# A change to a kernel

A Trainium2 kernel in Tile for eight cores. Each change is traced through the code before it is run; then its result is given, and at the end why.

## The inputs

From the reference program:

~~~python
kernel_name = 'mk_adaln_d1_jaxref_r8_93625d'
~~~

The reference program's inputs, by name, type and shape, before any split over the cores:

~~~text
L0_attn_x: bfloat16 [4, 512, 512]
L0_attn_wq_a: bfloat16 [128, 512]
L0_attn_q_a_ln_w: bfloat16 [128]
L0_attn_wq_b: bfloat16 [4096, 128]
L0_attn_wkv_a: bfloat16 [96, 512]
L0_attn_kv_a_ln_w: bfloat16 [32]
L0_attn_wkv_b: bfloat16 [6144, 32]
L0_attn_wo: bfloat16 [512, 4096]
L0_ffn_w_gate: bfloat16 [1376, 512]
L0_ffn_w_up: bfloat16 [1376, 512]
L0_ffn_w_down: bfloat16 [512, 1376]
L0_c: bfloat16 [4, 512]
L0_wmod: bfloat16 [512, 3072]
~~~

## The kernel

This version passes the check below.

~~~python
import contextlib
import math
import ml_dtypes
import numpy as np
import concourse.bass as bass
import concourse.tile as tile
from concourse import mybir
BF = mybir.dt.bfloat16
F32 = mybir.dt.float32
F16 = mybir.dt.float16
ALU = mybir.AluOpType
AF = mybir.ActivationFunctionType
AX = mybir.AxisListType
P = 128
NCORES = 8
GROUPS = [list(range(8))]
BATCH = ("core_a", "core_b")
ALL = ("core_a", "core_b", "hbm")
SCALE = 128 ** -0.5 * (0.1 * math.log(128.0) + 1.0) ** 2
NEG = -1e30
NI = 1376
IC = 172
def input_shard_spec():
    return {
        "L0_attn_x": (BATCH, None, None),
        "L0_wmod": (None, ALL),
        "L0_attn_wq_b": (ALL, None),
        "L0_attn_wkv_b": (ALL, None),
        "L0_attn_wo": (None, ALL),
        "L0_ffn_w_gate": (ALL, None),
        "L0_ffn_w_up": (ALL, None),
        "L0_ffn_w_down": (ALL, None),
    }
def _slots(p):
    return [3 - p, p, 1 - p, 2 - 2 * p]
def _tables():
    dim, base, factor = 64, 10000.0, 128.0
    def corr(r):
        return dim * math.log(1024 / (r * 2 * math.pi)) / (2 * math.log(base))
    low = max(math.floor(corr(32.0)), 0)
    high = min(math.ceil(corr(1.0)), dim - 1)
    hi = high + 0.001 if low == high else float(high)
    ramp = np.clip((np.arange(dim // 2, dtype=np.float32) - low) / (hi - low), 0.0, 1.0)
    keep = 1.0 - ramp
    extra = 1.0 / base ** (np.arange(0, dim, 2, dtype=np.float32) / dim)
    inv = extra / factor * (1.0 - keep) + extra * keep
    f = np.outer(np.arange(512, dtype=np.float32), inv)
    cos, sin = np.cos(f).astype(np.float32), np.sin(f).astype(np.float32)
    tk = np.zeros((2, P, 4, 2, 32), np.float32)
    tq = np.zeros((2, P, 2, 256), np.float32)
    for p in range(2):
        for s, t in enumerate(_slots(p)):
            tk[p, :, s, 0] = cos[t * P:(t + 1) * P]
            tk[p, :, s, 1] = sin[t * P:(t + 1) * P]
            if s < 2:
                c = np.repeat(cos[t * P:(t + 1) * P].T, 4, axis=0)
                d = np.repeat(sin[t * P:(t + 1) * P].T, 4, axis=0)
                tq[p, :, 0, s * P:(s + 1) * P] = c
                tq[p, :, 1, s * P:(s + 1) * P] = d
    cst = np.zeros((P, 448), np.float32)
    cst[:, 0:128] = np.eye(P)
    q, k = np.arange(P)[:, None], np.arange(P)[None, :]
    cst[:, 128:256] = np.where(k <= q, 0.0, NEG)
    cst[:, 320:448] = np.where(k <= q, 0.0, NEG).T
    for i in range(32):
        cst[64 + 2 * i, 256 + i] = 1.0
        cst[64 + 2 * i + 1, 256 + 32 + i] = 1.0
    bf = ml_dtypes.bfloat16
    return (tk.reshape(2 * P, 256), tq.astype(np.float16).reshape(2 * P, 512), cst.astype(bf),
            np.eye(P, dtype=np.float16))
def kernel(tc: tile.TileContext, ins: dict, outs: list) -> None:
    nc = tc.nc
    out = outs[0]
    x, c, wmod = ins["L0_attn_x"], ins["L0_c"], ins["L0_wmod"]
    wqa, wkva = ins["L0_attn_wq_a"], ins["L0_attn_wkv_a"]
    wqb, wkvb, wo = ins["L0_attn_wq_b"], ins["L0_attn_wkv_b"], ins["L0_attn_wo"]
    wg, wu, wd = ins["L0_ffn_w_gate"], ins["L0_ffn_w_up"], ins["L0_ffn_w_down"]
    tk_np, tq_np, cst_np, idh_np = _tables()
    tk_d = nc.inline_tensor(tk_np, name="tabk")
    tq_d = nc.inline_tensor(tq_np, name="tabq")
    cst_d = nc.inline_tensor(cst_np, name="tabc")
    idh_d = nc.inline_tensor(idh_np, name="tabi")
    pid = nc.partition_id()
    par = pid % 2
    batch = pid // 2
    with contextlib.ExitStack() as ctx:
        wp = ctx.enter_context(tc.sbuf_pool(name="w", bufs=1))
        work = ctx.enter_context(tc.sbuf_pool(name="work", bufs=3))
        pmm = ctx.enter_context(tc.psum_pool(name="pmm", bufs=3))
        pst = ctx.enter_context(tc.psum_pool(name="pst", bufs=3))
        pac = ctx.enter_context(tc.psum_pool(name="pac", bufs=2))
        def mm(shape, dt=F32):
            return pmm.tile(shape, dt, tag="mm", name="mm")
        def st(shape, dt=F32):
            return pst.tile(shape, dt, tag="st", name="st")
        def ac(shape, dt=F32):
            return pac.tile(shape, dt, tag="acc", name="acc")
        def W(shape, dt, name):
            return wp.tile(shape, dt, name=name)
        xs = W([P, 4, 512], BF, "xs")
        cst = W([P, 448], BF, "cst")
        idh = W([P, P], F16, "idh")
        wqkv = W([P, 2, 512], BF, "wqkv")
        c16 = W([16, P], BF, "c16")
        wmS = W([P, 4, 384], BF, "wmS")
        one = ctx.enter_context(tc.sbuf_pool(name="one", bufs=1))
        wq_sb = W([P, 4, 128], BF, "wq_sb")
        wk_sb = W([64, 4, 32], BF, "wk_sb")
        wv_sb = W([P, 4, 32], BF, "wv_sb")
        kvb = wkvb[:, :].rearrange("(h d) r -> d h r", d=192)
        tk = W([P, 4, 64], F32, "tk")
        tq = W([P, 2, 256], F16, "tq")
        qlwB = W([P, P], BF, "qlwB")
        kvw = W([P, 32], BF, "kvw")
        wo_sb = W([P, 4, 512], BF, "wo_sb")
        wgu = W([86, 2, 2, 512], BF, "wgu")
        wd_sb = W([64, NI], BF, "wd_sb")
        offs = [(3 - par), par, (1 - par), (2 - par * 2)]
        warm = W([P, 1], F32, "warm")
        nc.vector.memset(warm[:], 0.0)
        nc.scalar.activation(warm[:], warm[:], AF.Exp)
        nc.sync.dma_start(out=c16[:], in_=c[:, :].rearrange("b (k p) -> (b k) p", p=P))
        nc.sync.dma_start(out=wmS[:], in_=wmod[:, :].rearrange("(k p) n -> p k n", p=P))
        nc.scalar.dma_start(out=cst[:], in_=cst_d[:, :])
        nc.scalar.dma_start(out=wqkv[0:96, 1, :], in_=wkva[:, :])
        nc.scalar.dma_start(out=wqkv[:, 0, :], in_=wqa[:, :])
        for s in range(4):
            nc.sync.dma_start(out=xs[:, s, :], in_=x[0, bass.ds(offs[s] * P, P), :])
        nc.gpsimd.dma_start(out=idh[:], in_=idh_d[:, :])
        nc.sync.dma_start(out=wq_sb[:], in_=wqb[:, :].rearrange("(h d) q -> d h q", d=P))
        nc.sync.dma_start(out=wk_sb[:], in_=kvb[0:64])
        ident = cst[:, 0:128]
        maskn = cst[:, 128:256]
        maskT = cst[:, 320:448]
        ones32 = W([P, P], F32, "ones32")
        eps5 = W([P, 1], F32, "eps5")
        nc.vector.memset(eps5[:], 1e-5)
        asum = W([P, 4], F32, "asum")
        nc.vector.memset(asum[:], 0.0)
        td = W([P, 11, 64], F16, "td")
        nc.vector.memset(td[:, 10, :], 0.0)
        ones16 = W([P, P], F16, "ones16")
        n192 = W([P, 1], F32, "n192")
        nmx = [W([P, P], F16, f"nmx{i}") for i in range(2)]
        early = tc.manual_schedule(engines={mybir.EngineType.PE, mybir.EngineType.Pool, mybir.EngineType.DVE, mybir.EngineType.Activation, mybir.EngineType.SP})
        early.__enter__()
        cTp = ac([P, 16], BF)
        nc.tensor.transpose(cTp[:], c16[:], ident[0:16, 0:16])
        e = W([P, 16], F32, "silu_e")
        sg = W([P, 16], F32, "silu_g")
        nc.scalar.activation(e[:], cTp[:], AF.Exp, scale=-1.0)
        nc.vector.tensor_scalar(e[:], e[:], 1.0, None, ALU.add)
        nc.vector.reciprocal(sg[:], e[:])
        nc.vector.tensor_tensor(e[:], cTp[:], sg[:], ALU.mult)
        scH = W([P, 2, 4, 4], BF, "scH")
        scv = scH[:].rearrange("p h b k -> p h (b k)")
        nc.vector.tensor_copy(scv[:, 0], e[:])
        nc.vector.tensor_tensor(scv[:, 1], e[:], scv[:, 0], ALU.subtract)
        msnd = W([P, 3, 4], F32, "msnd")
        mlo = W([P, 3, 4], F32, "mlo")
        m_all = W([P, 8, 12], F32, "m_all")
        psm = ac([P, 3, 2, 4])
        for m in range(3):
            for k in range(4):
                nc.tensor.matmul(psm[:, m], wmS[:, k, P * m:P * (m + 1)], scH[:, :, :, k], start=(k == 0), stop=(k == 3))
        nc.vector.tensor_copy(mlo[:], psm[:, :, 1])
        nc.vector.tensor_tensor(msnd[:], psm[:, :, 0], mlo[:], ALU.add)
        with tc.collective(replica_groups=GROUPS, shared_outs=[m_all[:]], sems=1, stream="m") as cc:
            inc = cc.remote_dma_broadcast_einops(m_all[:], msnd[:].rearrange("p m b -> p (m b)"), remote_sem=cc.sems[0], repeat="R p f -> S p R f")
            cc.wait_inc(cc.sems[0], inc, acquire=[m_all[:]])
        nc.sync.dma_start(out=tk[:].rearrange("p a b -> p (a b)"), in_=tk_d[bass.ds(par * P, P), :])
        nc.sync.dma_start(out=tq[:].rearrange("p a b -> p (a b)"), in_=tq_d[bass.ds(par * P, P), :])
        nc.gpsimd.dma_start(out=qlwB[:], in_=ins["L0_attn_q_a_ln_w"][:].rearrange("(o r) -> o r", o=1).broadcast_to([P, P]))
        nc.gpsimd.dma_start(out=kvw[:], in_=ins["L0_attn_kv_a_ln_w"][:].rearrange("(o r) -> o r", o=1).broadcast_to([P, 32]))
        nc.gpsimd.dma_start(out=wv_sb[:], in_=kvb[64:192])
        nc.gpsimd.dma_start(out=wo_sb[:], in_=wo[:, :].rearrange("(b p) n -> p b n", p=P))
        wT = W([P, 4, 224], BF, "wT")
        ps = mm([P, 4, 96], BF)
        for k in range(4):
            nc.tensor.transpose(ps[:, k, :], wqkv[0:96, 1, P * k:P * (k + 1)], ident[0:96, 0:96])
        nc.scalar.activation(warm[:], sg[:, 0:1], AF.Sqrt)
        nc.scalar.copy(wT[:, :, 0:96], ps[:])
        ps = mm([P, 4, 128], BF)
        for k in range(4):
            nc.tensor.transpose(ps[:, k, :], wqkv[:, 0, P * k:P * (k + 1)], ident)
        nc.scalar.copy(wT[:, :, 96:224], ps[:])
        mv = W([P, 4, 2], F32, "mv")
        xT = W([P, 4, 512], BF, "xT")
        bss = [work.tile([P, 6], F32, tag=f"bs{s}", name="bs", bufs=1) for s in range(4)]
        def tok(s):
            ps = (mm, st)[s % 2]([P, 4, P], BF)
            for k in range(4):
                nc.tensor.transpose(ps[:, k, :], xs[:, s, P * k:P * (k + 1)], ident)
            nc.scalar.copy(xT[:, :, P * s:P * (s + 1)], ps[:])
        for s in range(4):
            nc.vector.bn_stats(bss[s][:], xs[:, s, :])
            tok(s)
        for s in range(4):
            nc.vector.bn_aggr(mv[:, s, :], bss[s][:])
        r1 = W([P, 4], F32, "r1")
        sd = W([P, 4], F32, "sd")
        nc.scalar.activation(sd[:], mv[:, :, 1], AF.Sqrt, bias=eps5[:])
        ep = W([P, 4], F32, "ep")
        nc.vector.tensor_scalar(ep[:], mv[:, :, 1], 1e-5, 1e-6, ALU.add, ALU.mult)
        stt = W([P, 4, 2], F16, "stt")
        nc.vector.tensor_copy(stt[:, :, 0], mv[:, :, 0])
        nc.vector.tensor_copy(stt[:, :, 1], sd[:])
        nc.vector.reciprocal(r1[:], sd[:])
        wcat = W([P, 3, 32, 4], F16, "wcat")
        ps = mm([P, 4, 32])
        ps2 = mm([P, 2, 4, 32])
        for h in range(4):
            nc.tensor.matmul(ps[:, h, :], wq_sb[0:64, h, :], wk_sb[:, h, :], start=True, stop=True)
        for h in range(4):
            nc.tensor.matmul(ps2[:, :, h, :], wq_sb[64:128, h, :], cst[64:128, 256:320], start=True, stop=True)
        nc.scalar.copy(wcat[:, 0].rearrange("p r h -> p h r"), ps[:])
        nc.vector.tensor_copy(wcat[:, 1:3].rearrange("p j r h -> p j h r"), ps2[:])
        wq_all = W([P, 8, 384], F16, "wq_all")
        with tc.collective(replica_groups=GROUPS, shared_outs=[wq_all[:]], sems=1) as cc:
            inc = cc.remote_dma_broadcast_einops(wq_all[:], wcat[:].rearrange("p j r h -> p (j r h)"), remote_sem=cc.sems[0], repeat="R p f -> S p R f")
            cc.wait_inc(cc.sems[0], inc, acquire=[wq_all[:]])
        nc.gpsimd.memset(ones32[:], 1.0)
        nc.gpsimd.memset(n192[:], -192.0)
        nc.gpsimd.memset(ones16[:], 1.0)
        for t in nmx:
            nc.gpsimd.memset(t[:], 0.0)
        nc.gpsimd.dma_start(out=wgu[:, 0], in_=wg[:, :].rearrange("(a p) n -> p a n", p=86))
        nc.gpsimd.dma_start(out=wgu[:, 1], in_=wu[:, :].rearrange("(a p) n -> p a n", p=86))
        nc.gpsimd.dma_start(out=wd_sb[:], in_=wd[:, :])
        m24 = W([P, 6, 4], F32, "m24")
        nc.vector.tensor_copy(m24[:].rearrange("p i k -> p (i k)").unsqueeze(2), m_all[:].rearrange("p r (m b) -> p (r m) b", b=4)[:, :, bass.ds(batch, 1)])
        ca = W([P, 4], F32, "ca")
        sca = W([P, 4, 2], F16, "sca")
        nc.vector.tensor_scalar(ca[:], m24[:, 1], 1.0, None, ALU.add)
        nc.vector.tensor_scalar(sca[:, :, 0], ca[:], -1.0, None, ALU.mult)
        nc.vector.tensor_copy(sca[:, :, 1], m24[:, 0])
        wS = W([P, 4, 224], F16, "wS")
        for k in range(4):
            nc.vector.tensor_scalar(wS[:, k, :], wT[:, k, :], ca[:, k:k + 1], None, ALU.mult)
        augT = W([2, 4, P], F16, "augT")
        ps = mm([2, 4, P], F16)
        for s in range(4):
            nc.tensor.transpose(ps[:, s, :], stt[:, s, :], idh[:])
        nc.scalar.copy(augT[:], ps[:])
        psq = st([P, 2, P])
        psk = st([P, 4, 96])
        augW = W([2, 224], F16, "augW")
        ps = mm([2, 224])
        for k in range(4):
            nc.tensor.matmul(ps[:], sca[:, k, :], wT[:, k, :], start=(k == 0), stop=(k == 3))
        nc.scalar.copy(augW[:], ps[:])
        qparts = [(psq[:, s, :], s, 96, 224) for s in range(2)]
        kparts = [(psk[:, s, :], s, 0, 96) for s in range(4)]
        for parts in (qparts, kparts):
            for dst, s, lo, hi in parts:
                for k in range(4):
                    nc.tensor.matmul(dst, xT[:, k, P * s:P * (s + 1)], wS[:, k, lo:hi], start=(k == 0 and s == 0), stop=False, skip_group_check=True)
            for dst, s, lo, hi in parts:
                nc.tensor.matmul(dst, augT[:, s, :], augW[:, lo:hi], start=False, stop=True, skip_group_check=True)
        nc.vector.tensor_tensor(tk[:], tk[:], r1[:].unsqueeze(2).to_broadcast([P, 4, 64]), ALU.mult)
        woT = W([P, 4, 512], BF, "woT")
        def prep_woT(h):
            ps = ac([P, 4, P], BF)
            for b in range(4):
                nc.tensor.transpose(ps[:, b, :], wo_sb[:, b, P * h:P * (h + 1)], ident)
            nc.scalar.copy(woT[:, h, :], ps[:].rearrange("p a b -> p (a b)"))
        junk = W([P, 3, P], F32, "junk")
        ss = W([P, 6], F32, "ss")
        rq = W([P, 2], F32, "rq")
        rk = W([P, 4], F32, "rk")
        jk4 = junk[:, 2].rearrange("p (s r) -> p s r", r=32)
        for s in range(2):
            nc.scalar.activation(junk[:, s], psq[:, s, :], AF.Square, accum_out=ss[:, s:s + 1])
        nc.vector.scalar_tensor_tensor(rq[:], ss[:, 0:2], 1.0 / 128, ep[:, 0:2], ALU.mult, ALU.add)
        nc.scalar.activation(rq[:], rq[:], AF.Sqrt)
        nc.scalar.activation(jk4, psk[:, :, 0:32], AF.Square)
        prep_woT(0)
        prep_woT(1)
        nc.vector.reciprocal(rq[:], rq[:])
        qn = W([P, 2, P], F16, "qn")
        qlT = W([P, 256], F16, "qlT")
        ps = mm([P, 2, P], F16)
        for s in range(2):
            nc.vector.scalar_tensor_tensor(qn[:, s, :], psq[:, s, :], rq[:, s:s + 1], qlwB[:], ALU.mult, ALU.mult)
            nc.tensor.transpose(ps[:, s, :], qn[:, s, :], idh[:])
        nc.vector.tensor_copy(qlT[:], ps[:].rearrange("p a b -> p (a b)"))
        nc.vector.tensor_reduce(ss[:, 2:6], jk4, AX.X, ALU.add)
        nc.vector.scalar_tensor_tensor(rk[:], ss[:, 2:6], 1.0 / 32, ep[:], ALU.mult, ALU.add)
        rs4 = W([P, 4], F32, "rs4")
        nc.scalar.activation(rs4[:], rk[:], AF.Sqrt)
        nc.vector.reciprocal(rk[:], rs4[:])
        kvaug = W([P, 4, 33], F16, "kvaug")
        kcat = W([P, 4, 97], F16, "kcat")
        tkv = tk[:].rearrange("p s (a f) -> p s a f", a=2)
        kpe = psk[:, :, 32:96].rearrange("p s (f t) -> p s f t", t=2)
        ra = W([P, 4, 4, 32], F32, "ra")
        KT = W([97, 4, P], F16, "KT")
        def keys_a():
            nc.vector.memset(kvaug[:, :, 32:33], 1.0)
            nc.vector.memset(kcat[:, :, 96:97], 1.0)
            nc.vector.tensor_tensor(ra[:, 0], kpe[:, :, :, 0], tkv[:, :, 0, :], ALU.mult)
            nc.vector.tensor_tensor(ra[:, 1], kpe[:, :, :, 1], tkv[:, :, 1, :], ALU.mult)
            nc.vector.tensor_tensor(ra[:, 2], kpe[:, :, :, 1], tkv[:, :, 0, :], ALU.mult)
            nc.vector.tensor_tensor(ra[:, 3], kpe[:, :, :, 0], tkv[:, :, 1, :], ALU.mult)
        def keys_b():
            for s in range(4):
                nc.vector.scalar_tensor_tensor(kvaug[:, s, 0:32], psk[:, s, 0:32], rk[:, s:s + 1], kvw[:], ALU.mult, ALU.mult)
            nc.vector.tensor_tensor(kcat[:, :, 32:64], ra[:, 0], ra[:, 1], ALU.subtract)
            nc.vector.tensor_tensor(kcat[:, :, 64:96], ra[:, 2], ra[:, 3], ALU.add)
            nc.vector.tensor_copy(kcat[:, :, 0:32], kvaug[:, :, 0:32])
        def keys_c():
            ps = mm([97, 4, P], F16)
            for s in range(4):
                nc.tensor.transpose(ps[:, s, :], kcat[:, s, :], idh[:])
            nc.scalar.copy(KT[:], ps[:])
        ga16 = W([P, 512], F16, "ga16")
        gb16 = W([P, 512], F16, "gb16")
        cb = W([P, 4], F32, "cb")
        sb_ = m24[:, 3]
        gab = W([P, 2, 4], F32, "gab")
        gm = W([P, 2, 4], F32, "gm")
        dg = W([P, 2, 4, P], F16, "dg")
        def gate_a():
            gv = m24[:].rearrange("p (a i) k -> p a i k", a=2)[:, :, 2, :]
            nc.vector.tensor_scalar(gm[:], gv, 0.0, 2.0, ALU.is_ge, ALU.mult)
            nc.vector.scalar_tensor_tensor(gab[:], gm[:], -1.0, gv, ALU.add, ALU.mult)
            nc.vector.tensor_scalar(gab[:], gab[:], 0.25, None, ALU.max)
            nc.vector.scalar_tensor_tensor(gab[:], gm[:], -1.0, gab[:], ALU.add, ALU.mult)
            nc.vector.tensor_scalar(cb[:], m24[:, 4], 1.0, None, ALU.add)
            for i in range(2):
                nc.gpsimd.tensor_tensor(dg[:, i], idh[:].unsqueeze(1).to_broadcast([P, 4, P]), gab[:, i].unsqueeze(2).to_broadcast([P, 4, P]), ALU.mult)
        def prep_sum(i):
            jk = one.tile([86, NI], BF, tag="g1", name="jk")
            n, f = (86, 1024) if i < 2 else (64, NI)
            src = wgu[:, i].rearrange("p a n -> p (a n)") if i < 2 else wd_sb[:]
            nc.scalar.activation(jk[0:n, 0:f], src, AF.Abs, accum_out=asum[0:n, i:i + 1])
        Q = wp.tile([P, 32, 256], F16, tag="Qo", name="Q")
        def qproj_a(g):
            p1 = st([P, 2, 256])
            for j in range(2):
                nc.tensor.matmul(p1[:, j, :], wq_all[:, g, P * (j + 1):P * (j + 2)], qlT[:], start=True, stop=True)
            ab = work.tile([P, 3, 256], F16, tag="ab", name="ab")
            nc.scalar.copy(ab[:, 0:2], p1[:])
            p2 = st([P, 256])
            nc.tensor.matmul(p2[:], wq_all[:, g, 0:P], qlT[:], start=True, stop=True)
            nc.scalar.copy(ab[:, 2], p2[:])
            return ab
        def qproj_b(g, ab):
            u = work.tile([P, 2, 256], F16, tag="u", name="u")
            v = work.tile([P, 2, 256], F16, tag="v", name="v")
            tqb = [tq[:, i, :].unsqueeze(1).to_broadcast([P, 2, 256]) for i in range(2)]
            eng = nc.vector if g < 2 else nc.gpsimd
            eng.tensor_tensor(u[:], ab[:, 0:2], tqb[0], ALU.mult)
            eng.tensor_tensor(v[:], ab[:, 0:2], tqb[1], ALU.mult)
            rp = work.tile([P, 2, 256], F16, tag="rp", name="rp")
            eng.tensor_tensor(rp[:, 0], u[:, 0], v[:, 1], ALU.subtract)
            eng.tensor_tensor(rp[:, 1], u[:, 1], v[:, 0], ALU.add)
            nc.sync.dma_start(out=Q[0:32, 4 * g:4 * g + 4, :], in_=ab[:, 2, :])
            return rp
        def qproj_c(g, rp):
            nc.sync.dma_start(out=Q[32:64, 4 * g:4 * g + 4, :], in_=rp[:, 0, :])
            nc.sync.dma_start(out=Q[64:96, 4 * g:4 * g + 4, :], in_=rp[:, 1, :])
        ab0 = qproj_a(0)
        keys_a()
        ab1 = qproj_a(1)
        qproj_c(0, qproj_b(0, ab0))
        keys_b()
        keys_c()
        prep_woT(2)
        prep_woT(3)
        qproj_c(1, qproj_b(1, ab1))
        ab2 = qproj_a(2)
        rp2 = qproj_b(2, ab2)
        gate_a()
        prep_sum(0)
        nc.scalar.activation(warm[:], rs4[:, 0:1], AF.Exp, scale=-1.0)
        O = W([P, 2, 32, 32], F16, "O")
        OT = W([P, 8, 256], F16, "OT")
        held = {}
        def s_items(g):
            nm = nmx[g % 2]
            nv = nm[:, 0:8].rearrange("p (h t) -> p h t", t=2)
            def one_head(h):
                ps = mm([P, 384])
                H = 4 * g + h
                nc.tensor.matmul(ps[:], Q[0:96, H, 0:P], KT[0:96, 0:3, :].rearrange("p a b -> p (a b)"), start=True, stop=False, skip_group_check=True)
                nc.tensor.matmul(ps[:, 0:P], ident, maskn, start=False, stop=True, skip_group_check=True)
                nc.vector.tensor_reduce(nv[:, h, 0:1], ps[:], AX.X, ALU.max, negate=True)
            def second():
                ps = mm([P, 4, P])
                for h in range(4):
                    nc.tensor.matmul(ps[:, h, :], Q[0:96, 4 * g + h, P:256], KT[0:96, 1, :], start=(h == 0), stop=False, skip_group_check=True)
                nc.tensor.matmul(ps[:], ident, maskn.unsqueeze(1).to_broadcast([P, 4, P]), start=False, stop=True, skip_group_check=True)
                nc.vector.tensor_reduce(nv[:, :, 1], ps[:], AX.X, ALU.max, negate=True)
            def last():
                ps = mm([P, 4, P])
                for h in range(4):
                    nc.tensor.matmul(ps[:, h, :], Q[0:96, 4 * g + h, bass.ds(par * P, P)], KT[0:96, 3, :], start=True, stop=True, skip_group_check=True)
                mw = work.tile([P, 4, 1], F16, tag="mw", name="mw")
                nc.vector.tensor_reduce(mw[:, :, 0], ps[:], AX.X, ALU.max, negate=True)
                nc.vector.tensor_tensor(nv[:, :, bass.ds(par, 1)], nv[:, :, bass.ds(par, 1)], mw[:], ALU.min)
            return [lambda h=h: one_head(h) for h in range(4)] + [second, last]
        def nm_row(g):
            pt = ac([P, P], F16)
            nc.tensor.transpose(pt[:], nmx[g % 2][:], idh[:])
            nT = work.tile([8, P], F16, tag="nT", name="nT")
            (nc.vector.tensor_copy if g == 7 else nc.scalar.copy)(nT[:], pt[0:8, :])
            nc.sync.dma_start(out=Q[96:97, 4 * g:4 * g + 4, :], in_=nT[:])
        def e_items(g, rings=(None,)):
            nxt = [0]
            def pt():
                nxt[0] += 1
                return (rings[nxt[0] % len(rings)] or st)([P, 512])
            G = slice(4 * g, 4 * g + 4)
            e0 = work.tile([P, 4, P], F16, tag="e0", name="e0")
            e1 = work.tile([P, 4, 2, P], F16, tag="e1", name="e1")
            e2 = work.tile([P, 4, P], F16, tag="e2", name="e2")
            e3 = work.tile([P, 4, P], F16, tag="e3", name="e3")
            held[g] = (e0, e1, e2, e3)
            def diag():
                p = pt()
                nc.tensor.matmul(p[:], KT[:, 0, :], Q[0:97, G, 0:P], start=True, stop=False)
                nc.tensor.matmul(p[:], ident, maskT.unsqueeze(1).to_broadcast([P, 4, P]), start=False, stop=True)
                nc.scalar.activation(e0[:].rearrange("p a b -> p (a b)"), p[:], AF.Exp, scale=SCALE)
            def full():
                p = pt()
                nc.tensor.matmul(p[:], KT[:, 2, :], Q[0:97, G, 0:P], start=True, stop=True)
                nc.scalar.activation(e2[:].rearrange("p a b -> p (a b)"), p[:], AF.Exp, scale=SCALE)
            def both(j):
                p = pt()
                nc.tensor.matmul(p[:], KT[:, 1, :], Q[0:97, 4 * g + 2 * j:4 * g + 2 * j + 2, :], start=True, stop=False)
                nc.tensor.matmul(p[:].rearrange("p (h t q) -> p h t q", h=2, t=2)[:, :, 1, :], ident, maskT.unsqueeze(1).to_broadcast([P, 2, P]), start=False, stop=True)
                nc.scalar.activation(e1[:, 2 * j:2 * j + 2].rearrange("p a b c -> p (a b c)"), p[:], AF.Exp, scale=SCALE)
            def last():
                p = pt()
                nc.tensor.matmul(p[:], KT[:, 3, :], Q[0:97, G, bass.ds(par * P, P)], start=True, stop=True)
                nc.scalar.activation(e3[:].rearrange("p a b -> p (a b)"), p[:], AF.Exp, scale=SCALE)
            return [diag, full, lambda: both(0), lambda: both(1), last]
        def avp(g):
            e0, e1, e2, e3 = held.pop(g)
            acc = ac([P, 4, 2, 33])
            for h in range(4):
                nc.tensor.matmul(acc[:, h, bass.ds(par, 1), :], e3[:, h, :], kvaug[:, 3, :], start=True, stop=False, skip_group_check=True)
                nc.tensor.matmul(acc[:, h, 0, :], e0[:, h, :], kvaug[:, 0, :], start=False, stop=False, skip_group_check=True)
                nc.tensor.matmul(acc[:, h, 0, :], e1[:, h, 0, :], kvaug[:, 1, :], start=False, stop=False, skip_group_check=True)
                nc.tensor.matmul(acc[:, h, 0, :], e2[:, h, :], kvaug[:, 2, :], start=False, stop=False, skip_group_check=True)
                nc.tensor.matmul(acc[:, h, 1, :], e1[:, h, 1, :], kvaug[:, 1, :], start=False, stop=True, skip_group_check=True)
            accs[g] = acc
        accs = {}
        def avn(g):
            av = accs.pop(g)[:].rearrange("p h t r -> p t h r")
            rec = work.tile([P, 2, 4, 1], F32, tag="rec", name="rec")
            nc.vector.reciprocal(rec[:], av[:, :, :, 32:33])
            nc.vector.tensor_tensor(O[:, :, 4 * g:4 * g + 4, :], av[:, :, :, 0:32], rec[:].to_broadcast([P, 2, 4, 32]), ALU.mult)
        def o_t(g):
            pt = ac([P, 2, P], F16)
            for t in range(2):
                nc.tensor.transpose(pt[:, t, :], O[:, t, 4 * g:4 * g + 4, :].rearrange("p a b -> p (a b)"), idh[:])
            nc.vector.tensor_copy(OT[:, g, :], pt[:].rearrange("p a b -> p (a b)"))
        aall = W([P, 8, 4], F32, "aall")
        scl = W([P, 4], F32, "scl")
        inv = W([P, 4], F32, "inv")
        s3 = W([P, 1], F32, "s3")
        wvo_all = W([P, 8, 512], F16, "wvo_all")
        tgu = W([P, 2, 4, IC], BF, "tgu")
        gu_all = W([P, 2, 4, 8, IC], BF, "gu_all")
        d_all = W([P, 8, 704], F16, "d_all")
        def prep_sum_gather():
            with tc.collective(replica_groups=GROUPS, shared_outs=[aall[:]], sems=1, stream="a") as cc:
                inc = cc.remote_dma_broadcast_einops(aall[:], asum[:], remote_sem=cc.sems[0], repeat="R p f -> S p R f")
                cc.wait_inc(cc.sems[0], inc, acquire=[aall[:]])
        def prep_thr():
            ps = ac([P, 8, 4])
            nc.tensor.matmul(ps[:].rearrange("p a b -> p (a b)"), ones32[:], aall[:].rearrange("p a b -> p (a b)"), start=True, stop=True)
            nc.vector.tensor_reduce(scl[:], ps[:].rearrange("p a b -> p b a"), AX.X, ALU.add)
            nc.vector.tensor_scalar(inv[:], scl[:], 1.0 / (NI * 512), 1e-5, ALU.mult, ALU.add)
            nc.vector.reciprocal(inv[:], inv[:])
            nc.gpsimd.tensor_scalar(scl[:], scl[:], 1.0 / (NI * 512), None, ALU.mult)
            nc.gpsimd.tensor_tensor(s3[:], scl[:, 0:1], scl[:, 1:2], ALU.mult)
            nc.gpsimd.tensor_tensor(s3[:], s3[:], scl[:, 2:3], ALU.mult)
        qts = {}
        def prep_quant(i, part):
            n, f = (86, 1024) if i < 2 else (64, NI)
            src = wgu[:, i].rearrange("p a n -> p (a n)") if i < 2 else wd_sb[:]
            if part == 0:
                qts[i] = W([86, NI], BF, f"qt{i}")
                nc.vector.tensor_scalar(qts[i][0:n, 0:f], src, inv[0:n, i:i + 1], 192.0, ALU.mult, ALU.add)
            else:
                qt = qts[i]
                nc.vector.tensor_scalar(qt[0:n, 0:f], qt[0:n, 0:f], 193.0, 191.0, ALU.min, ALU.max)
        def prep_qT(i):
            qt = qts[i]
            if i < 2:
                ps = ac([P, 4, IC], BF)
                for k in range(4):
                    for a in range(2):
                        nc.tensor.transpose(ps[:, k, 86 * a:86 * a + 86], qt[:, 512 * a + P * k:512 * a + P * (k + 1)], ident[0:86, 0:86])
                nc.scalar.activation(tgu[:, i], ps[:], AF.Identity, bias=n192[:])
            else:
                ps = ac([P, 11, 64], BF)
                for k in range(11):
                    m = min(P, NI - P * k)
                    nc.tensor.transpose(ps[0:m, k, :], qt[0:64, P * k:P * k + m], ident[0:64, 0:64])
                nc.scalar.activation(td[:, 0:10, :], ps[:, 0:10, :], AF.Identity, bias=n192[:])
                nc.scalar.activation(td[0:96, 10, :], ps[0:96, 10, :], AF.Identity, bias=n192[0:96])
        def prep_gather(i, k=0):
            if i < 2:
                K = slice(2 * k, 2 * k + 2)
                with tc.collective(replica_groups=GROUPS, shared_outs=[gu_all[:, i, K]], sems=1, stream=f"g{k % 2}") as cc:
                    inc = cc.remote_dma_broadcast_einops(gu_all[:, i, K], tgu[:, i, K], remote_sem=cc.sems[0], repeat="R p k i -> S p k R i")
                    cc.wait_inc(cc.sems[0], inc, acquire=[gu_all[:, i, K]])
            else:
                C = slice(176 * k, 176 * k + 176)
                with tc.collective(replica_groups=GROUPS, shared_outs=[d_all[:, :, C]], sems=1, stream=f"g{k % 2}") as cc:
                    inc = cc.remote_dma_broadcast_einops(d_all[:, :, C], td[:].rearrange("p a b -> p (a b)")[:, C], remote_sem=cc.sems[0], repeat="R p f -> S p R f")
                    cc.wait_inc(cc.sems[0], inc, acquire=[d_all[:, :, C]])
        wvo = W([P, 512], F16, "wvo")
        def prep_wvo():
            ps = ac([P, 512])
            for h in range(4):
                nc.tensor.matmul(ps[32 * h:32 * h + 32, :], wv_sb[:, h, :], woT[:, h, :], start=True, stop=True)
            nc.scalar.copy(wvo[:], ps[:])
        def prep_wvo_gather():
            with tc.collective(replica_groups=GROUPS, shared_outs=[wvo_all[:]], sems=1, stream="v") as cc:
                inc = cc.remote_dma_broadcast_einops(wvo_all[:], wvo[:], remote_sem=cc.sems[0], repeat="R p f -> S p R f")
                cc.wait_inc(cc.sems[0], inc, acquire=[wvo_all[:]])
        def gate_b(i):
            ps = ac([P, 512])
            nc.tensor.matmul(ps[:], ones16[:], dg[:, i].rearrange("p a b -> p (a b)"), start=True, stop=True)
            nc.scalar.copy((ga16, gb16)[i][:], ps[:])
        def fold_ga(g):
            (nc.gpsimd if g < 4 else nc.vector).tensor_tensor(wvo_all[:, g, :], wvo_all[:, g, :], ga16[:], ALU.mult)
        def fold_gb(lo, hi, eng):
            for r in range(lo, hi):
                dr = d_all[:, r, :].rearrange("p (k o) -> p k o", o=64)
                eng.tensor_tensor(dr, dr, gb16[:, 64 * r:64 * r + 64].unsqueeze(1).to_broadcast([P, 11, 64]), ALU.mult)
        x1 = W([P, 2, 512], F32, "x1")
        pwo = []
        def wo_part(t, lo, hi):
            if lo == 0:
                pwo.append((st, mm)[t]([P, 512]))
                nc.tensor.matmul(pwo[t][:], ident, xs[:, t, :], start=True, stop=False)
            for g in range(lo, hi):
                nc.tensor.matmul(pwo[t][:], OT[:, g, t * P:t * P + P], wvo_all[:, g, :], start=False, stop=(g == 7))
        def keep_warm(n):
            ps = mm([P, 512])
            for _ in range(n):
                nc.tensor.matmul(ps[:], ident, xs[:, 0, :], start=True, stop=True)
        def L(f, *a):
            return lambda: f(*a)
        Q0 = [[L(prep_quant, i, k) for k in range(2)] for i in range(3)]
        fill = {0: [[prep_wvo, prep_wvo_gather], [L(prep_sum, 1)]],
                1: [[L(prep_sum, 2), prep_sum_gather], []],
                2: [[L(gate_b, 0)], [prep_thr, Q0[0][0]]],
                3: [[Q0[0][1]], [Q0[1][0]]],
                4: [[Q0[1][1], L(prep_qT, 0)], [Q0[2][0], L(prep_gather, 0, 0), L(fold_ga, 0)]],
                5: [[Q0[2][1], L(prep_qT, 1)], [L(prep_gather, 0, 1), L(fold_ga, 1)]],
                6: [[L(prep_gather, 1, 0), L(prep_qT, 2)], [L(wo_part, 0, 0, 2), L(prep_gather, 1, 1), L(fold_ga, 2)]],
                7: [[L(prep_gather, 2, 0), L(fold_ga, 3)], [L(gate_b, 1), L(prep_gather, 2, 1), L(wo_part, 0, 2, 3)]]}
        E = {}
        abq = {}
        rps = {}
        def qa(g):
            abq[g] = qproj_a(g)
        def qb(g):
            rps[g] = qproj_b(g, abq.pop(g))
        def qc(g):
            qproj_c(g, rps.pop(g))
        rps[2] = rp2
        for g in range(8):
            S = s_items(g)
            if g >= 2:
                E[g - 2] = e_items(g - 2)
            e5 = E.get(g - 2, [L(int)] * 5)
            F0, F1 = fill[g]
            order = [S[0]]
            order += [S[1]]
            if g >= 4:
                order.append(L(o_t, g - 4))
            order += F0 + [S[2], e5[0]]
            if g >= 1:
                order.append(L(nm_row, g - 1))
            if g + 2 in rps or g + 2 < 8:
                order.append(L(qc, g + 2))
            if g + 3 < 8:
                order.append(L(qa, g + 3))
            order += [S[3], e5[1]]
            if g >= 3:
                order.append(L(avp, g - 3))
            order += [S[4], e5[2]]
            if g >= 3:
                order.append(L(avn, g - 3))
            order += [S[5], e5[3], e5[4]]
            if g + 3 < 8:
                order.append(L(qb, g + 3))
            order += F1
            for f in order:
                f()
        E6 = e_items(6)
        E7 = e_items(7, (mm, st))
        for f in [E6[0], L(nm_row, 7), E6[1], L(avp, 5), E6[2], L(avn, 5), L(prep_gather, 2, 2), L(prep_gather, 2, 3), L(fold_gb, 0, 5, nc.gpsimd), L(o_t, 4), E6[3], L(wo_part, 0, 3, 4), E6[4]] + [L(fold_ga, g) for g in range(4, 8)] + [
                  L(o_t, 5), L(wo_part, 1, 0, 2)] + E7[0:4] + [L(avp, 6), E7[4], L(avn, 6), L(wo_part, 0, 4, 6), L(o_t, 6), L(wo_part, 1, 2, 3),
                  L(avp, 7), L(avn, 7), L(wo_part, 0, 6, 7), L(wo_part, 1, 3, 4), L(o_t, 7), L(wo_part, 1, 4, 5), L(wo_part, 0, 7, 8), L(wo_part, 1, 5, 8), L(keep_warm, 4)]:
            f()
        h2T = W([P, 4, 256], F16, "h2T")
        nc.scalar.activation(warm[:], eps5[:], AF.Sqrt)
        m2 = [work.tile([P, 2], F32, tag=f"m2{t}", name="m2", bufs=1) for t in range(2)]
        rs = [work.tile([P, 1], F32, tag=f"rs{t}", name="rs", bufs=1) for t in range(2)]
        xn2 = [work.tile([P, 512], F16, tag=f"xn2{t}", name="xn2", bufs=1) for t in range(2)]
        def norm(t):
            nc.vector.bn_stats(bss[t][:], pwo[t][:])
            nc.vector.bn_aggr(m2[t][:], bss[t][:])
        dgr = [work.tile([P, P], F16, tag=f"dgr{t}", name="dgr", bufs=1) for t in range(2)]
        def norm_b(t):
            nc.scalar.activation(rs[t][:], m2[t][:, 1:2], AF.Sqrt, bias=eps5[:])
            nc.vector.tensor_scalar(xn2[t][:, 0:256], pwo[t][:, 0:256], m2[t][:, 0:1], None, ALU.subtract)
            nc.vector.reciprocal(rs[t][:], rs[t][:])
            nc.vector.tensor_scalar(dgr[t][:], idh[:], rs[t][:], None, ALU.mult)
            nc.vector.tensor_scalar(xn2[t][:, 256:512], pwo[t][:, 256:512], m2[t][:, 0:1], None, ALU.subtract)
        def h2(t):
            pp = [ac([P, 2, P]) for _ in range(2)]
            for k in range(4):
                nc.tensor.matmul(pp[k // 2][:, k % 2, :], xn2[t][:, P * k:P * (k + 1)], dgr[t][:], start=True, stop=True)
            for k in range(4):
                ps = pp[k // 2][:, k % 2, :]
                if k < 2:
                    nc.scalar.activation(h2T[:, k, t * P:t * P + P], ps, AF.Identity, bias=sb_[:, k:k + 1], scale=cb[:, k:k + 1])
                else:
                    nc.vector.tensor_scalar(h2T[:, k, t * P:t * P + P], ps, cb[:, k:k + 1], sb_[:, k:k + 1], ALU.mult, ALU.add)
        norm(0)
        norm_b(0)
        h2(0)
        norm(1)
        norm_b(1)
        nc.scalar.copy(x1[:, 0, :], pwo[0][:])
        inter = W([P, 2, 12, P], BF, "inter")
        guf = [gu_all[:, i].rearrange("p b r i -> p b (r i)") for i in range(2)]
        dv = d_all[:].rearrange("p r (k o) -> p k r o", o=64)
        ob = W([P, 2, 512], BF, "ob")
        oall = wp.tile([P, 8 * 1024], BF, tag="Qo", name="oall")
        def gateup(t, lo=0, hi=6):
            T = slice(t * P, t * P + P)
            for i in range(lo, hi):
                ps = (st, mm)[i % 2]([P, 2, 2, P])
                n = P if i < 5 else 96
                cs = 2 if i < 5 else 1
                for a in range(cs):
                    c0 = P * (2 * i + a)
                    for j in range(2):
                        for k in range(4):
                            nc.tensor.matmul(ps[0:n, j, a, :], guf[j][:, k, c0:c0 + n], h2T[:, k, T], start=(k == 0), stop=(k == 3))
                gs = work.tile([P, 2, P], BF, tag="gs", name="gs")
                nc.scalar.copy(gs[0:n, 0:cs], ps[0:n, 0, 0:cs])
                nc.vector.tensor_tensor(inter[0:n, t, 2 * i:2 * i + cs, :], ps[0:n, 1, 0:cs], gs[0:n, 0:cs], ALU.mult)
        def down(t, c0, n):
            C = slice(64 * c0, 64 * (c0 + n))
            ps = mm([P, n, 64])
            for i in range(11):
                m = min(P, NI - P * i)
                nc.tensor.matmul(ps[:], inter[0:m, t, i, :], dv[0:m, i, c0:c0 + n], start=(i == 0), stop=(i == 10))
            nc.vector.scalar_tensor_tensor(ob[:, t, C], ps[:].rearrange("p a b -> p (a b)"), s3[:], x1[:, t, C], ALU.mult, ALU.add)
        def land(t, c0, n):
            o0 = 8 * (512 * t + 64 * c0)
            return oall[:, o0:o0 + 512 * n].rearrange("p (r d) -> p r d", r=8)
        def land2(t, c0, n):
            a = c0 // 4 * 4
            return land(t, a, 4)[:, :, 64 * (c0 - a):64 * (c0 - a + n)]
        def send(t, c0, n, i):
            dst = land2(t, c0, n)
            C = slice(64 * c0, 64 * (c0 + n))
            inc = cc.remote_dma_broadcast_einops(dst, ob[:, t, C], remote_sem=cc.sems[i], repeat="R p f -> S p R f")
            cc.wait_inc(cc.sems[i], inc, acquire=[dst])
        def store(t, c0, n, i):
            C = slice(64 * c0, 64 * (c0 + n))
            ov = land(t, c0, n).rearrange("p (b q) d -> p b q d", q=2)
            for q in range(2):
                T = _slots(q)[t]
                eng = nc.sync if q == 0 or i < 4 else nc.scalar
                eng.dma_start(out=out[:, T * P:(T + 1) * P, C].rearrange("b p d -> p b d"), in_=ov[:, :, q, :])
        pieces = [(0, 0, 4), (0, 4, 4), (1, 0, 2), (1, 2, 2), (1, 4, 2), (1, 6, 2)]
        stores = {0: (0, 0, 4), 1: (0, 4, 4), 3: (1, 0, 4), 5: (1, 4, 4)}
        with tc.collective(replica_groups=GROUPS, shared_outs=[oall[:]], sems=6, stream="o") as cc:
            gateup(0, 0, 2)
            h2(1)
            nc.scalar.copy(x1[:, 1, :], pwo[1][:])
            gateup(0, 2, 4)
            fold_gb(5, 8, nc.vector)
            gateup(0, 4, 6)
            gateup(1, 0, 1)
            for i, p in enumerate(pieces):
                if i == 2:
                    gateup(1, 1, 6)
                down(*p)
                send(*p, i)
                if i in stores:
                    store(*stores[i], i)
        early.__exit__(None, None, None)
~~~

## The check

Each version is built for the chip and then run in the instruction-level simulator with its race detector on. The run must end, and the outputs must be finite and agree with the reference within bounds. A version can fail by a data race, a semaphore race, a deadlock, NaN or inf, wrong values, a read of memory that it has not written, or a refusal by the build. The simulator fills memory that was never written with NaN and refuses most reads of bytes that still belong to an earlier tile. Tile gives a tile its slot at its first write; tiles of one tag take their slots in the order in which the code first writes them, while other ready work may be reordered; a deadlock over slots is found when the kernel is built. The race detector takes semaphore waits and drains, with what follows from them, as order. Queue order serves between TensorE's matmuls and transposes, except in the row-tile case below; on another engine it does not order a compute instruction's write after an earlier compute instruction's read, whatever the distance. It also counts as data races, when nothing orders them, two engines on one PSUM bank and 32-partition quadrant, reads included; two matmuls from different row tiles of one tiling mode into one bank and quadrant; and two Pool instructions in which different Q7 cores both read or both write the same 16 partitions, the cores being counted from each operand's start partition. A wait on an engine's compute instruction covers its earlier compute instructions. Most reads of SBUF or PSUM bytes last written under another tensor's name are refused, padding included.

## Change 1, to the kernel above

~~~diff
--- before.py
+++ after.py
@@ -178,7 +178,6 @@
         ps = mm([P, 4, 96], BF)
         for k in range(4):
             nc.tensor.transpose(ps[:, k, :], wqkv[0:96, 1, P * k:P * (k + 1)], ident[0:96, 0:96])
-        nc.scalar.activation(warm[:], sg[:, 0:1], AF.Sqrt)
         nc.scalar.copy(wT[:, :, 0:96], ps[:])
         ps = mm([P, 4, 128], BF)
         for k in range(4):
@@ -198,14 +197,12 @@
         for s in range(4):
             nc.vector.bn_aggr(mv[:, s, :], bss[s][:])
         r1 = W([P, 4], F32, "r1")
-        sd = W([P, 4], F32, "sd")
-        nc.scalar.activation(sd[:], mv[:, :, 1], AF.Sqrt, bias=eps5[:])
         ep = W([P, 4], F32, "ep")
         nc.vector.tensor_scalar(ep[:], mv[:, :, 1], 1e-5, 1e-6, ALU.add, ALU.mult)
         stt = W([P, 4, 2], F16, "stt")
         nc.vector.tensor_copy(stt[:, :, 0], mv[:, :, 0])
-        nc.vector.tensor_copy(stt[:, :, 1], sd[:])
-        nc.vector.reciprocal(r1[:], sd[:])
+        nc.gpsimd.tensor_scalar(stt[:, :, 1], mv[:, :, 1], 1e-5, 0.5, ALU.add, ALU.pow)
+        nc.gpsimd.tensor_scalar(r1[:], mv[:, :, 1], 1e-5, -0.5, ALU.add, ALU.pow)
         wcat = W([P, 3, 32, 4], F16, "wcat")
         ps = mm([P, 4, 32])
         ps2 = mm([P, 2, 4, 32])
@@ -272,42 +269,38 @@
         for s in range(2):
             nc.scalar.activation(junk[:, s], psq[:, s, :], AF.Square, accum_out=ss[:, s:s + 1])
         nc.vector.scalar_tensor_tensor(rq[:], ss[:, 0:2], 1.0 / 128, ep[:, 0:2], ALU.mult, ALU.add)
-        nc.scalar.activation(rq[:], rq[:], AF.Sqrt)
+        nc.gpsimd.tensor_scalar(rq[:], rq[:], -0.5, None, ALU.pow)
         nc.scalar.activation(jk4, psk[:, :, 0:32], AF.Square)
-        prep_woT(0)
-        prep_woT(1)
-        nc.vector.reciprocal(rq[:], rq[:])
         qn = W([P, 2, P], F16, "qn")
         qlT = W([P, 256], F16, "qlT")
+        tkv = tk[:].rearrange("p s (a f) -> p s a f", a=2)
+        kpe = psk[:, :, 32:96].rearrange("p s (f t) -> p s f t", t=2)
+        ra = W([P, 4, 4, 32], F32, "ra")
+        def kmul(i):
+            nc.vector.tensor_tensor(ra[:, i], kpe[:, :, :, (0, 1, 1, 0)[i]], tkv[:, :, i % 2, :], ALU.mult)
         ps = mm([P, 2, P], F16)
         for s in range(2):
             nc.vector.scalar_tensor_tensor(qn[:, s, :], psq[:, s, :], rq[:, s:s + 1], qlwB[:], ALU.mult, ALU.mult)
             nc.tensor.transpose(ps[:, s, :], qn[:, s, :], idh[:])
+        kmul(0)
         nc.vector.tensor_copy(qlT[:], ps[:].rearrange("p a b -> p (a b)"))
         nc.vector.tensor_reduce(ss[:, 2:6], jk4, AX.X, ALU.add)
         nc.vector.scalar_tensor_tensor(rk[:], ss[:, 2:6], 1.0 / 32, ep[:], ALU.mult, ALU.add)
-        rs4 = W([P, 4], F32, "rs4")
-        nc.scalar.activation(rs4[:], rk[:], AF.Sqrt)
-        nc.vector.reciprocal(rk[:], rs4[:])
+        nc.gpsimd.tensor_scalar(rk[:], rk[:], -0.5, None, ALU.pow)
         kvaug = W([P, 4, 33], F16, "kvaug")
         kcat = W([P, 4, 97], F16, "kcat")
-        tkv = tk[:].rearrange("p s (a f) -> p s a f", a=2)
-        kpe = psk[:, :, 32:96].rearrange("p s (f t) -> p s f t", t=2)
-        ra = W([P, 4, 4, 32], F32, "ra")
         KT = W([97, 4, P], F16, "KT")
+        kvr = W([P, 4, 32], F32, "kvr")
         def keys_a():
             nc.vector.memset(kvaug[:, :, 32:33], 1.0)
             nc.vector.memset(kcat[:, :, 96:97], 1.0)
-            nc.vector.tensor_tensor(ra[:, 0], kpe[:, :, :, 0], tkv[:, :, 0, :], ALU.mult)
-            nc.vector.tensor_tensor(ra[:, 1], kpe[:, :, :, 1], tkv[:, :, 1, :], ALU.mult)
-            nc.vector.tensor_tensor(ra[:, 2], kpe[:, :, :, 1], tkv[:, :, 0, :], ALU.mult)
-            nc.vector.tensor_tensor(ra[:, 3], kpe[:, :, :, 0], tkv[:, :, 1, :], ALU.mult)
-        def keys_b():
-            for s in range(4):
-                nc.vector.scalar_tensor_tensor(kvaug[:, s, 0:32], psk[:, s, 0:32], rk[:, s:s + 1], kvw[:], ALU.mult, ALU.mult)
-            nc.vector.tensor_tensor(kcat[:, :, 32:64], ra[:, 0], ra[:, 1], ALU.subtract)
-            nc.vector.tensor_tensor(kcat[:, :, 64:96], ra[:, 2], ra[:, 3], ALU.add)
-            nc.vector.tensor_copy(kcat[:, :, 0:32], kvaug[:, :, 0:32])
+            for i in range(1, 4):
+                kmul(i)
+            nc.vector.tensor_tensor(kvr[:], psk[:, :, 0:32], rk[:].unsqueeze(2).to_broadcast([P, 4, 32]), ALU.mult)
+            nc.gpsimd.tensor_tensor(kcat[:, :, 32:64], ra[:, 0], ra[:, 1], ALU.subtract)
+            nc.gpsimd.tensor_tensor(kcat[:, :, 64:96], ra[:, 2], ra[:, 3], ALU.add)
+            nc.gpsimd.tensor_tensor(kvaug[:, :, 0:32], kvr[:], kvw[:].unsqueeze(1).to_broadcast([P, 4, 32]), ALU.mult)
+            nc.gpsimd.tensor_copy(kcat[:, :, 0:32], kvaug[:, :, 0:32])
         def keys_c():
             ps = mm([97, 4, P], F16)
             for s in range(4):
@@ -364,16 +357,14 @@
         keys_a()
         ab1 = qproj_a(1)
         qproj_c(0, qproj_b(0, ab0))
-        keys_b()
         keys_c()
-        prep_woT(2)
-        prep_woT(3)
+        ab2 = qproj_a(2)
         qproj_c(1, qproj_b(1, ab1))
-        ab2 = qproj_a(2)
         rp2 = qproj_b(2, ab2)
+        prep_woT(0)
+        prep_woT(1)
         gate_a()
         prep_sum(0)
-        nc.scalar.activation(warm[:], rs4[:, 0:1], AF.Exp, scale=-1.0)
         O = W([P, 2, 32, 32], F16, "O")
         OT = W([P, 8, 256], F16, "OT")
         held = {}
@@ -520,10 +511,11 @@
             for h in range(4):
                 nc.tensor.matmul(ps[32 * h:32 * h + 32, :], wv_sb[:, h, :], woT[:, h, :], start=True, stop=True)
             nc.scalar.copy(wvo[:], ps[:])
-        def prep_wvo_gather():
-            with tc.collective(replica_groups=GROUPS, shared_outs=[wvo_all[:]], sems=1, stream="v") as cc:
-                inc = cc.remote_dma_broadcast_einops(wvo_all[:], wvo[:], remote_sem=cc.sems[0], repeat="R p f -> S p R f")
-                cc.wait_inc(cc.sems[0], inc, acquire=[wvo_all[:]])
+        def prep_wvo_gather(k):
+            C = slice(256 * k, 256 * k + 256)
+            with tc.collective(replica_groups=GROUPS, shared_outs=[wvo_all[:, :, C]], sems=1, stream=f"g{k}") as cc:
+                inc = cc.remote_dma_broadcast_einops(wvo_all[:, :, C], wvo[:, C], remote_sem=cc.sems[0], repeat="R p f -> S p R f")
+                cc.wait_inc(cc.sems[0], inc, acquire=[wvo_all[:, :, C]])
         def gate_b(i):
             ps = ac([P, 512])
             nc.tensor.matmul(ps[:], ones16[:], dg[:, i].rearrange("p a b -> p (a b)"), start=True, stop=True)
@@ -549,10 +541,10 @@
         def L(f, *a):
             return lambda: f(*a)
         Q0 = [[L(prep_quant, i, k) for k in range(2)] for i in range(3)]
-        fill = {0: [[prep_wvo, prep_wvo_gather], [L(prep_sum, 1)]],
-                1: [[L(prep_sum, 2), prep_sum_gather], []],
-                2: [[L(gate_b, 0)], [prep_thr, Q0[0][0]]],
-                3: [[Q0[0][1]], [Q0[1][0]]],
+        fill = {0: [[], [L(prep_sum, 1)]],
+                1: [[L(prep_sum, 2), prep_sum_gather], [L(prep_woT, 2)]],
+                2: [[L(gate_b, 0), L(prep_woT, 3)], [prep_thr, Q0[0][0]]],
+                3: [[Q0[0][1], prep_wvo, L(prep_wvo_gather, 0)], [Q0[1][0], L(prep_wvo_gather, 1)]],
                 4: [[Q0[1][1], L(prep_qT, 0)], [Q0[2][0], L(prep_gather, 0, 0), L(fold_ga, 0)]],
                 5: [[Q0[2][1], L(prep_qT, 1)], [L(prep_gather, 0, 1), L(fold_ga, 1)]],
                 6: [[L(prep_gather, 1, 0), L(prep_qT, 2)], [L(wo_part, 0, 0, 2), L(prep_gather, 1, 1), L(fold_ga, 2)]],
@@ -603,7 +595,6 @@
                   L(avp, 7), L(avn, 7), L(wo_part, 0, 6, 7), L(wo_part, 1, 3, 4), L(o_t, 7), L(wo_part, 1, 4, 5), L(wo_part, 0, 7, 8), L(wo_part, 1, 5, 8), L(keep_warm, 4)]:
             f()
         h2T = W([P, 4, 256], F16, "h2T")
-        nc.scalar.activation(warm[:], eps5[:], AF.Sqrt)
         m2 = [work.tile([P, 2], F32, tag=f"m2{t}", name="m2", bufs=1) for t in range(2)]
         rs = [work.tile([P, 1], F32, tag=f"rs{t}", name="rs", bufs=1) for t in range(2)]
         xn2 = [work.tile([P, 512], F16, tag=f"xn2{t}", name="xn2", bufs=1) for t in range(2)]
@@ -612,18 +603,17 @@
             nc.vector.bn_aggr(m2[t][:], bss[t][:])
         dgr = [work.tile([P, P], F16, tag=f"dgr{t}", name="dgr", bufs=1) for t in range(2)]
         def norm_b(t):
-            nc.scalar.activation(rs[t][:], m2[t][:, 1:2], AF.Sqrt, bias=eps5[:])
+            nc.gpsimd.tensor_scalar(rs[t][:], m2[t][:, 1:2], 1e-5, -0.5, ALU.add, ALU.pow)
             nc.vector.tensor_scalar(xn2[t][:, 0:256], pwo[t][:, 0:256], m2[t][:, 0:1], None, ALU.subtract)
-            nc.vector.reciprocal(rs[t][:], rs[t][:])
             nc.vector.tensor_scalar(dgr[t][:], idh[:], rs[t][:], None, ALU.mult)
             nc.vector.tensor_scalar(xn2[t][:, 256:512], pwo[t][:, 256:512], m2[t][:, 0:1], None, ALU.subtract)
         def h2(t):
             pp = [ac([P, 2, P]) for _ in range(2)]
             for k in range(4):
-                nc.tensor.matmul(pp[k // 2][:, k % 2, :], xn2[t][:, P * k:P * (k + 1)], dgr[t][:], start=True, stop=True)
+                nc.tensor.matmul(pp[k % 2][:, k // 2, :], xn2[t][:, P * k:P * (k + 1)], dgr[t][:], start=True, stop=True)
             for k in range(4):
-                ps = pp[k // 2][:, k % 2, :]
-                if k < 2:
+                ps = pp[k % 2][:, k // 2, :]
+                if k % 2 == 0:
                     nc.scalar.activation(h2T[:, k, t * P:t * P + P], ps, AF.Identity, bias=sb_[:, k:k + 1], scale=cb[:, k:k + 1])
                 else:
                     nc.vector.tensor_scalar(h2T[:, k, t * P:t * P + P], ps, cb[:, k:k + 1], sb_[:, k:k + 1], ALU.mult, ALU.add)
@@ -680,16 +670,15 @@
         pieces = [(0, 0, 4), (0, 4, 4), (1, 0, 2), (1, 2, 2), (1, 4, 2), (1, 6, 2)]
         stores = {0: (0, 0, 4), 1: (0, 4, 4), 3: (1, 0, 4), 5: (1, 4, 4)}
         with tc.collective(replica_groups=GROUPS, shared_outs=[oall[:]], sems=6, stream="o") as cc:
-            gateup(0, 0, 2)
+            gateup(0, 0, 3)
             h2(1)
             nc.scalar.copy(x1[:, 1, :], pwo[1][:])
-            gateup(0, 2, 4)
+            gateup(0, 3, 4)
             fold_gb(5, 8, nc.vector)
             gateup(0, 4, 6)
-            gateup(1, 0, 1)
             for i, p in enumerate(pieces):
                 if i == 2:
-                    gateup(1, 1, 6)
+                    gateup(1)
                 down(*p)
                 send(*p, i)
                 if i in stores:
~~~

### Trace

1. The hunks, in order.
- The `warm` Sqrt preload goes.
- `sd` and its Sqrt go. `stt[:, :, 1]` and `r1` now come from Pool `tensor_scalar` with `ALU.pow`.
- `rq` and `rk` get an in-place Pool pow. `rs4` goes, and `prep_woT(0)`/`(1)` move.
- `kmul` replaces the four `ra` products, `kvr` [P,4,32] F32 is new, and `keys_b` merges into `keys_a` with four Pool ops.
- `ab2 = qproj_a(2)` moves up, and the Exp on `rs4` goes.
- `prep_wvo_gather(k)` sends halves of 256 columns on streams `g0`/`g1`.
- `fill` moves `prep_woT(2)`, `prep_woT(3)`, `prep_wvo` and both gathers.
- The tail Sqrt goes, `norm_b` uses Pool pow, and `h2` regroups `pp` by `k % 2`.
- `gateup` is split 0..3, 3..4, 4..6, then `gateup(1)`.

2. Removed names. Does any line still read `sd`, `rs4` or `keys_b`? Readers of `sd` were the `stt` copy and the `r1` reciprocal, both replaced. Readers of `rs4` were the `rk` reciprocal and the Exp on `warm`, both gone. The `keys_b()` call is gone too. `warm` keeps its memset and first Exp. `eps5` is written and no longer read, which harms nothing.

3. Values of the powers. `r1` was 1/sqrt(var+1e-5) and is now `(mv+1e-5)^-0.5`. `stt[:, :, 1]` was the F16 copy of the square root and is now `(mv+1e-5)^0.5` written to F16. `rq` is `ss/128 + ep`, raised to -0.5, equal to Sqrt then reciprocal. `rk` is alike. In `norm_b`, `m2[:, 1:2]` plus 1e-5 to -0.5 is the old pair. All bases are positive because `bn_aggr` variance is not negative and 1e-5 (or `ep`) is added.

4. Legality of the Pool operands. `mv`, `stt`, `r1`, `rq`, `rk`, `m2` and `rs` all come from `W` or `work`, so SBUF. The Trainium skill's PSUM page says that GpSimd cannot touch PSUM, so the `psk` reads matter: `kmul` and `kvr` are `nc.vector`, and Pool reads only `ra`, `kvr`, `kvw`, `kvaug`. Each DVE op has one PSUM input (`kpe` or `psk`) and one SBUF input, inside the limit of one PSUM tensor. Whether Pool implements `pow` is not stated by the Trainium skill. The printed code shows Pool `tensor_scalar` with mult only, so this stays a small unknown.

5. Writers before readers on the key path. `kmul(i)` uses `(0, 1, 1, 0)[i]` and `i % 2`: i=0 gives x0·cos, i=1 x1·sin, i=2 x1·cos, i=3 x0·sin, the four old products. `kmul(0)` follows `tk *= r1` in the text. `kmul(1..3)` run in `keys_a` before the subtract and add. `kvr = psk*rk`, then `kvaug = kvr*kvw`, the old product. `kcat[:, :, 0:32]` copies `kvaug` afterwards. Columns 32:33 of `kvaug` and 96:97 of `kcat` keep their DVE memsets. All 97 columns are covered: 0:32, 32:64, 64:96, 96:97.

6. Could Pool's read of `kvaug` just after Pool wrote it race between Q7 cores? Both operands start at partition 0, so core k handles 16k..16k+15 in both and no core reads another's partitions. The tracked dependency covers the rest. The in-place pows on `rq` and `rk` have the same partition split. Their DVE producers and consumers are cross-engine pairs, for which semaphores are generated.

7. Does any slot of `st` (3) lock? After the tiles of `tok(1)` and `tok(3)`, first writes before the loop run `psq`, `psk`, p1(0), p2(0), p1(1), p2(1), p1(2), p2(2). `psq` ends at the second `qn`. p2(0) needs a slot while `psk` and p1(0) may be held, and `psq` is free after `qn`, which needs only Pool's `rq`. `psk`'s last read is now `kvr` in `keys_a`, ahead of ab1 in the text. `kvr` waits on `rk` from Pool, which waits on a DVE op earlier in that queue. p1(2) waits at worst for ACT copies of ab0 and ab1. No edge points back.
For `ab` (3): ab0, ab1, ab2 fill the slots, and ab3 in loop g=0 waits for `qproj_b(0)` on DVE and its Q store, both earlier. `rp` likewise: rp0, rp1, rp2, with rp3 made after `qc(2)` in the g=0 list.

8. Pool queue. Order: the `m` gather, weight loads, two pows after `mv`, the `wq` gather, memsets and loads, `rq`, `rk`, four key ops, `qproj_b(2)`, `dg`. `rq` depends on `psq`, hence on `m_all` and the local weights, not on a later Pool op. If Pool waits for `wq_all` before `rq`, each core's `wcat` send is already ahead, so no core waits on a peer that waits on it. Closed.

9. `woT` and its readers. `prep_woT(0)`, `(1)` run before the loop, `(2)` in g=1 F1, `(3)` in g=2 F0, `prep_wvo` in g=3 F0. All four heads are written before `prep_wvo` reads them. The `ac` tag has two slots: at g=3 `prep_wvo` precedes `nm_row(2)` and `avp(0)`, and its tile ends with one ACT copy. No tile of `ac` is held unfinished across it.

10. The halved gather. k=0 sends columns 0:256, k=1 256:512, each landing in `wvo_all[:, :, C]`, [P,8,256], against a [P,256] source: the form of the `d_all` pieces. Union: 512 columns. `fold_ga(0)` comes in g=4 F1, after both calls in g=3, and reads a whole row; both acquires cover it. `ga16` is written by `gate_b(0)` at g=2.
Might reuse of `g0`/`g1` let increments meet the wrong wait? Stream g0 holds wvo0, then (0,0), (1,0), (2,0), (2,2); g1 holds wvo1, then (0,1), (1,1), (2,1), (2,3). The same order stands on every core, each collective asks its own `sems=1`, and the old code already queued successive collectives on those streams. The semaphore assignment itself is not printed, so nothing in the lines gives a double match.

11. `h2`: `pp[k % 2][:, k // 2]`. k=0 to bank 0 slot 0, k=1 to bank 1 slot 0, k=2 to bank 0 slot 1, k=3 to bank 1 slot 1. ACT takes k=0 and 2 (bank 0), DVE takes k=1 and 3 (bank 1), so each bank has one reading engine. Could ACT read k=0 while PE writes k=2 in that bank? All four matmuls precede the reads in the text and same-bank pairs of two engines are serialized. Each group is one matmul with start, so clearing bits leaves the other half's data.

12. `gateup` split. For t=0 the ranges 0:3, 3:4, 4:6 cover i=0..5 once; `gateup(1)` defaults to 0:6, once, after `h2(1)` wrote `h2T` for t=1. Does the extra i=2 before the `x1[:, 1]` copy starve a pool? i=0 and i=2 use `st`, i=1 uses `mm`; `pwo[1]` holds one `mm` slot and two remain. `pwo[0]` was already copied. `down(0, ...)` needs only t=0. `fold_gb(5, 8)` still precedes every `down`.

13. Space: `kvr` adds 512 B per partition and two small tiles leave. The tile shapes sum to roughly 190 KB against about 208 KiB, so there is room.

14. Weighing. The riskiest new accesses are the split `wvo_all` landing and the Pool chain into `kcat`. `cc.wait_inc(cc.sems[0], inc, acquire=[wvo_all[:, :, C]])` closes the first, and equal start partitions with tracked dependencies close the second. What remains is the acceptance of `ALU.pow` on Pool and stream reuse, neither shown to fail. The forecast is a pass.

Verdict before the run: it passes the check (chance of passing: 86 in 100).

### Result

The version was refused by the build.

~~~text
AssertionError: tensor_scalar on nc.gpsimd: op0=add and op1=pow must each be one of bypass, add, subtract, mult, max, min, is_equal, is_gt, is_ge, is_le, is_lt, the Pool engine's TENSOR_SCALAR op set (neuron-cc: NCC_IXCG966 "Instruction engine check failed (Pool)"; a bit-vector op pair is a Vector-engine-only form there, NCC_IBIR766). not_equal and the bit-vector ops run on nc.vector.tensor_scalar; divide, pow, mod and abs_max on neither engine's tensor_scalar
~~~

## Trying a fix

The message refuses a Pool `tensor_scalar` with op0=add and op1=pow: `pow` is outside Pool's TENSOR_SCALAR set and, it adds, is on neither engine's `tensor_scalar`. Step 4 left this open as a small unknown. The pair fits the `stt` and `r1` lines, which come first, and `norm_b`; `rq` and `rk` carry `pow` as op0, so all five lines need mending. Moving them to `nc.vector` cannot help. A repair has to give x^0.5 and x^-0.5 of positive bases. Since x^a = exp(a·ln x), ScalarE can supply them with Ln followed by Exp at scale 0.5 or -0.5, with `eps5` as the bias where 1e-5 was added. This keeps Sqrt and the DVE reciprocals out, as the change intended; `r1`, `rq`, `rk` and `rs` hold their own logarithm, so no tile is added.

~~~diff
--- before.py
+++ after.py
@@ -202,6 +202,7 @@
         stt = W([P, 4, 2], F16, "stt")
         nc.vector.tensor_copy(stt[:, :, 0], mv[:, :, 0])
-        nc.gpsimd.tensor_scalar(stt[:, :, 1], mv[:, :, 1], 1e-5, 0.5, ALU.add, ALU.pow)
-        nc.gpsimd.tensor_scalar(r1[:], mv[:, :, 1], 1e-5, -0.5, ALU.add, ALU.pow)
+        nc.scalar.activation(r1[:], mv[:, :, 1], AF.Ln, bias=eps5[:])
+        nc.scalar.activation(stt[:, :, 1], r1[:], AF.Exp, scale=0.5)
+        nc.scalar.activation(r1[:], r1[:], AF.Exp, scale=-0.5)
         wcat = W([P, 3, 32, 4], F16, "wcat")
         ps = mm([P, 4, 32])
@@ -270,5 +271,6 @@
             nc.scalar.activation(junk[:, s], psq[:, s, :], AF.Square, accum_out=ss[:, s:s + 1])
         nc.vector.scalar_tensor_tensor(rq[:], ss[:, 0:2], 1.0 / 128, ep[:, 0:2], ALU.mult, ALU.add)
-        nc.gpsimd.tensor_scalar(rq[:], rq[:], -0.5, None, ALU.pow)
+        nc.scalar.activation(rq[:], rq[:], AF.Ln)
+        nc.scalar.activation(rq[:], rq[:], AF.Exp, scale=-0.5)
         nc.scalar.activation(jk4, psk[:, :, 0:32], AF.Square)
         qn = W([P, 2, P], F16, "qn")
@@ -287,5 +289,6 @@
         nc.vector.tensor_reduce(ss[:, 2:6], jk4, AX.X, ALU.add)
         nc.vector.scalar_tensor_tensor(rk[:], ss[:, 2:6], 1.0 / 32, ep[:], ALU.mult, ALU.add)
-        nc.gpsimd.tensor_scalar(rk[:], rk[:], -0.5, None, ALU.pow)
+        nc.scalar.activation(rk[:], rk[:], AF.Ln)
+        nc.scalar.activation(rk[:], rk[:], AF.Exp, scale=-0.5)
         kvaug = W([P, 4, 33], F16, "kvaug")
         kcat = W([P, 4, 97], F16, "kcat")
@@ -604,5 +607,6 @@
         dgr = [work.tile([P, P], F16, tag=f"dgr{t}", name="dgr", bufs=1) for t in range(2)]
         def norm_b(t):
-            nc.gpsimd.tensor_scalar(rs[t][:], m2[t][:, 1:2], 1e-5, -0.5, ALU.add, ALU.pow)
+            nc.scalar.activation(rs[t][:], m2[t][:, 1:2], AF.Ln, bias=eps5[:])
+            nc.scalar.activation(rs[t][:], rs[t][:], AF.Exp, scale=-0.5)
             nc.vector.tensor_scalar(xn2[t][:, 0:256], pwo[t][:, 0:256], m2[t][:, 0:1], None, ALU.subtract)
             nc.vector.tensor_scalar(dgr[t][:], idh[:], rs[t][:], None, ALU.mult)
~~~

No `ALU.pow` is left, and the new operations are tracked ScalarE activations on SBUF tiles whose writers all stand earlier, so queue order closes no cycle. The bases stay positive, and no space is added. The new risks are acceptance of Ln, which the kernel did not use before, and its error, small beside the F16 operands. A fault in the split gather or the reordered key path could still be hidden behind the build refusal, but none shows in the lines. Chance of passing: 84 in 100.

The patched version passed the check.

The run confirms that the build accepts the `AF.Ln` and `AF.Exp` lines that stand in for the five refused ones, and that the outputs stay within the bounds; the patched version was not run on a chip. It does not show how close each power is, since no hunk was tested alone. The patch cures the fault and adds no order beyond that of its own data and of its place in the ScalarE queue. It gives up the move of the powers to Pool, which return to ScalarE as Ln and Exp. No other line holds `ALU.pow`.

## Why change 1 failed

The deciding rule comes from the build's own check: each op of a Pool `tensor_scalar` must belong to that instruction's op set, wherever its operands lie, and `pow` is outside it for both Pool and the Vector engine. Before the change, the roots were taken by ScalarE with `AF.Sqrt`, followed by `nc.vector.reciprocal` where the inverse was wanted, so no `tensor_scalar` had to hold a power.

On a chip. The build refuses this version, so no program exists and nothing reaches a chip.

The trace in hindsight. Step 4 fell short. It checked that the Pool operands lie in SBUF, then left the op as a small unknown, though five new lines depend on it. Step 14 repeated that its acceptance was not "shown to fail".

The printed code gave a warning short of proof: each `tensor_scalar` in the passing kernel uses add, mult, subtract, min, max or `is_ge`, and roots go through `AF.Sqrt`. Five uses of an op seen nowhere before deserved more weight than a chance of 86 in 100 leaves. Step 3 verified the values of the powers, which does not bear on whether the instruction accepts them.

The races, slots and streams of steps 6 to 12 did not decide this run, which stopped at the build. The patched version replaces the five lines alone, keeps the split gather and the new key path, and passes.

To carry over. When a change puts a `tensor_scalar` on Pool or gives one there a new ALU op, check each op against that instruction's op set as well as the operand memory; `pow` is refused there and on `nc.vector.tensor_scalar` too, while the patched version takes the same powers of positive values with Ln and then Exp on ScalarE.
